# A change to a kernel

A Trainium2 kernel in raw Bass. Each change is traced through the code before it is run; then its result is given, and at the end why.

## The inputs

From the reference program:

~~~python
kernel_name = 'mk_conv_preact_d2_conv_nhwc128_6751e1'
~~~

The reference program's inputs, by name, type and shape:

~~~text
x: float32 [1, 512, 512, 128]
L0_conv_Wa1: float32 [128, 16]
L0_conv_ba1: float32 [16]
L0_conv_Wa2: float32 [128, 16]
L0_conv_ba2: float32 [16]
L0_conv_Wb1: float32 [128, 16]
L0_conv_bb1: float32 [16]
L0_conv_Wb2: float32 [128, 16]
L0_conv_bb2: float32 [16]
L0_conv_ln2_g: float32 [16]
L0_conv_ln2_b: float32 [16]
L0_conv_Wg: float32 [128, 128]
L0_conv_bg: float32 [128]
L0_conv_Wz: float32 [16, 128]
L0_conv_bz: float32 [128]
L1_conv_mask: float32 [1, 512, 512]
L1_conv_ln1_w: float32 [128]
L1_conv_ln1_b: float32 [128]
L1_conv_pi_w: float32 [128, 128]
L1_conv_pi_b: float32 [128]
L1_conv_gi_w: float32 [128, 128]
L1_conv_gi_b: float32 [128]
L1_conv_ln2_w: float32 [64]
L1_conv_ln2_b: float32 [64]
L1_conv_po_w: float32 [128, 64]
L1_conv_po_b: float32 [128]
L1_conv_go_w: float32 [128, 64]
L1_conv_go_b: float32 [128]
~~~

## The kernel

This version passes the check below. Parts that the changes do not touch are left out, as marked.

~~~python
import concourse.bass as bass
from concourse import mybir
from contextlib import ExitStack
FP32 = mybir.dt.float32
BF16 = mybir.dt.bfloat16
FP16 = mybir.dt.float16
ALU = mybir.AluOpType
ACT = mybir.ActivationFunctionType
AX = mybir.AxisListType
P = 128
BANK = 512
GN_EPS = 1e-5
LN_EPS = 1e-5
# ... lines 14 to 18 left out
    def sbuf(self, name, shape, dtype=FP32):
        return self.stack.enter_context(self.nc.sbuf_tensor(f"{self.tag}_{name}", shape, dtype))
    def psum(self, name, shape, dtype=FP32):
        return self.stack.enter_context(self.nc.psum_tensor(f"{self.tag}_{name}", shape, dtype))
    def sem(self, name):
        handle = self.nc.alloc_semaphore(name=f"{self.tag}_{name}")
        self.handles.append(handle)
        return handle
# ... lines 27 to 30 left out
    def sems(self, name, n):
        return [self.sem(f"{name}{i}") for i in range(n)]
# ... lines 33 to 50 left out
        loaded, built, turned, kept = s.sem("loaded"), s.sem("built"), s.sem("turned"), s.sem("kept")
        biased, centred, done = s.sem("biased"), s.sem("centred"), s.sem("done")
        rounded = s.sem("rounded")
# ... lines 54 to 193 left out
def norm_from_moments(nc, s, block, K, moments, moments_ready):
    var, deviation = s.sbuf("gn_var", [P, 1]), s.sbuf("gn_dev", [P, 1])
    chain, var_ready, dev_ready = s.sem("gn_chain"), s.sem("gn_var_ready"), s.sem("gn_dev_ready")
# ... lines 197 to 214 left out
def stage1_statistics(nc, K, W, x, N, ahead):
    T, BY_ACT = 128, 6
    BY_DVE = 32 - BY_ACT
    chunks = N * N // P // T
    x_v = x.rearrange("(p n t) c -> n p t c", p=P, t=T)
    with ExitStack() as stack:
        s = Scope(nc, stack, "s1")
        xt = s.sbuf("xt", [P, 2, T, P])
        loaded = s.sems("loaded", 2)
# ... lines 224 to 231 left out
        sums, total = s.sbuf("sums", [P, 2, BY_ACT, chunks]), s.sbuf("total", [P, 2, BY_ACT])
        mv = s.sbuf("mv", [P, BY_DVE, 2])
        square = s.sbuf("square", [P, BY_DVE])
# ... lines 235 to 237 left out
        summed, reduced = s.sem("summed"), s.sem("reduced")
# ... lines 239 to 309 left out
def gates_input(nc, stack, x, N):
# ... lines 311 to 313 left out
    CB = N // P
    x_v = x.rearrange("(i p q) c -> p i q c", q=CB, p=P)
    e.xt = s.sbuf("xt", [P, e.GROUPS, e.U, CB, P])
    e.loaded = s.sems("loaded", e.GROUPS)
# ... lines 318 to 321 left out
def stage2_gates(nc, K, ahead, ab_d, N):
    CB, U, GROUPS, SLOTS = N // P, ahead.U, ahead.GROUPS, 3
    xt, loaded, load = ahead.xt, ahead.loaded, ahead.load
# ... lines 325 to 329 left out
    with ExitStack() as stack:
        s = Scope(nc, stack, "s2")
        high, low = s.sbuf("high", [P, GROUPS, U, N], FP16), s.sbuf("low", [P, GROUPS, U, N], FP16)
        first, gate = s.sbuf("first", [P, 2, N]), s.sbuf("gate", [P, 2, N])
        ab = s.sbuf("ab", [P, 2, 3, N])
# ... lines 335 to 337 left out
        stored = s.sems("stored", 2)
        shifted, folded, turned, rounded, rest_ready, done, opened, gated, sig = [
            s.sem(n) for n in ("shifted", "folded", "turned", "rounded", "rest_ready", "done", "opened", "gated", "sig")]
        @block_of(nc)
        def _(block):
            @block.sync
            def _(sp):
# ... lines 345 to 347 left out
                def store(r, half, n=3):
                    sp.wait_ge(sig, r * GROUPS + (3 * half + n + 2))
                    sp.dma_start(ab_v[:, bass.ds(r * GROUPS + 3 * half, n), :], ab[:, half, 0:n, :]).then_inc(stored[half], 16)
# ... lines 351 to 365 left out
            def _(pe):
# ... lines 367 to 370 left out
                def turn(r, g, h):
                    k, n = g % GROUPS, (2 * g + h) % SLOTS
                    if h == 0:
                        pe.wait_ge(loaded[k], (r + g // GROUPS) * 16 + 16)
                    pe.wait_ge(rest_ready, r * PAIRS + (2 * g + h + 1))
                    for j in range(2):
                        for q in range(CB):
                            last = pe.transpose(x_ps[:, n, j, q * P:(q + 1) * P], xt[:, k, 2 * h + j, q, :], K.ident[:])
                    last.then_inc(turned, 1)
                def product(r, g, m):
# ... lines 381 to 385 left out
                    half = slice(32 * m, 32 * m + 32)
# ... lines 387 to 398 left out
                for g in range(2):
                    for h in range(2):
                        turn(0, g, h)
                for m in range(2):
                    product(0, 0, m)
# ... lines 404 to 409 left out
            def _(act):
                act.sem_inc(sig, 2)
                act.sem_inc(opened, 1)
                def round_high(r, g, h):
                    act.wait_ge(turned, r * PAIRS + (2 * g + h + 1))
                    if h == 0:
                        act.wait_ge(done, r * PAIRS + (2 * g + 2))
                    act.activation(high[:, g % GROUPS, 2 * h:2 * h + 2, :], x_ps[:, (2 * g + h) % SLOTS, :, 0:N], ACT.Copy,
                                   scale=K.gn_scale[:]).then_inc(rounded, 1)
                def open_first(r, g):
                    act.wait_ge(done, r * PAIRS + (2 * g + 1 + 2 * GROUPS))
                    act.wait_ge(gated, r * GROUPS + (g + 1))
                    act.activation(first[:, g % 2, :], p_ps[:, 0, 0:N], ACT.Identity, bias=bias[:, 0:1]).then_inc(opened, 1)
                def sigmoid(r, g):
                    k = g % GROUPS
                    act.wait_ge(gated, r * GROUPS + (g + 1 + 2))
                    if k % 3 == 0:
                        act.wait_ge(stored[k // 3], (r + g // GROUPS) * 16 + 16)
                    act.activation(ab[:, k // 3, k % 3, :], gate[:, g % 2, :], ACT.Sigmoid).then_inc(sig, 1)
                def step(r, g, end=None):
                    sigmoid(r, g)
                    if end is None or g + 3 < end:
                        round_high(r, g + 3, 0)
                    if end is None or g + 2 < end:
                        open_first(r, g + 2)
                    if end is None or g + 3 < end:
                        round_high(r, g + 3, 1)
                for g in range(2):
                    for h in range(2):
                        round_high(0, g, h)
                act.wait_ge(folded, 2)
                open_first(0, 0)
                round_high(0, 2, 0)
                open_first(0, 1)
                round_high(0, 2, 1)
# ... lines 445 to 451 left out
            def _(dve):
                dve.sem_inc(rest_ready, SLOTS)
                dve.sem_inc(gated, 2)
                for m in range(2):
                    dve.wait_ge(shifted, m + 1)
                    dve.tensor_tensor(bias[:, m:m + 1], p_ps[:, m, 0:1], K.bias4[:, m:m + 1], ALU.add).then_inc(folded, 1)
                dve.wait_ge(folded, 2)
                def rest(r, g, h):
                    dve.wait_ge(rounded, r * PAIRS + (2 * g + h + 1))
                    dve.scalar_tensor_tensor(low[:, g % GROUPS, 2 * h:2 * h + 2, :], x_ps[:, (2 * g + h) % SLOTS, :, 0:N], K.gn_scale[:],
                                             high[:, g % GROUPS, 2 * h:2 * h + 2, :], ALU.mult, ALU.subtract).then_inc(rest_ready, 1)
                def multiply(r, g):
# ... lines 464 to 466 left out
                    dve.scalar_tensor_tensor(gate[:, g % 2, :], p_ps[:, 1, 0:N], bias[:, 1:2], first[:, g % 2, :],
                                             ALU.add, ALU.mult).then_inc(gated, 1)
                def step(r, g, end=None):
                    multiply(r, g)
                    if end is None or g + 2 < end:
                        for h in range(2):
                            rest(r, g + 2, h)
                for g in range(2):
                    for h in range(2):
                        rest(0, g, h)
                with dve.Fori(0, REPS - 1) as r:
                    for g in range(GROUPS):
                        step(r, g)
# ... lines 480 to 671 stand in the diff
    x_v = x.rearrange("(i p q) c -> p i q c", q=CB, p=P)
    with ExitStack() as stack:
        s = Scope(nc, stack, "s4")
        xt = s.sbuf("xt", [P, GROUPS, U, CB, P])
        zt = s.sbuf("zt", [P, GROUPS, U, N], FP16)
        xT = s.sbuf("xT", [P, 8, N])
        g = s.sbuf("g", [P, 2, N])
        gz = s.sbuf("gz", [P, 4, N])
        x1T = s.sbuf("x1T", [P, GROUPS, U, N])
        stats = s.sbuf("stats", [P, N, 6])
        mv = s.sbuf("mv", [P, 2])
        pair = s.sbuf("pair", [P, 2])
        Wg = s.sbuf("Wg", [P, P])
        bg = s.sbuf("bg", [P, 1])
        x_ps = s.psum("x_ps", [P, 4, BANK])
        g_ps = s.psum("g_ps", [P, 2, BANK])
        z_ps = s.psum("z_ps", [P, 2, BANK])
        loaded, z_loaded, stored = s.sems("loaded", GROUPS), s.sems("z_loaded", GROUPS), s.sems("stored", GROUPS)
        turned, kept, g_prod, z_prod, sig, mixed, added, counted = [
            s.sem(n) for n in ("turned", "kept", "g_prod", "z_prod", "sig", "mixed", "added", "counted")]
        padded, folded, shifted, moments_ready, chain = s.sem("padded"), s.sem("folded"), s.sem("shifted"), s.sem("moments_ready"), s.sem("chain")
        @block_of(nc)
        def _(block):
# ... lines 695 to 697 left out
            def _(sp):
                def load_x(r, n):
                    for k in (0, 2):
                        sp.dma_start(xt[:, n, k:k + 2, :, :], x_v[:, bass.ds(r * ROWS + (U * n + k), 2)]).then_inc(loaded[n], 16)
                def load_z(r, n):
                    for k in range(2):
                        sp.dma_start(zt[32 * k:32 * k + 32, n, :, :], z_d[:, bass.ds(r * ROWS + U * n, U), :]).then_inc(z_loaded[n], 16)
                def group(r, n):
                    sp.wait_ge(turned, r * ROWS + (U * n + U))
# ... lines 707 to 709 left out
                for n in range(GROUPS):
                    sp.sem_inc(stored[n], 16)
# ... lines 712 to 716 left out
                for n in range(GROUPS):
                    sp.wait_ge(stored[n], ahead.BODY // ROWS * 16 + 16)
                for k in range(ahead.GROUPS):
                    ahead.load(sp, 0, k)
                for n in range(GROUPS):
                    sp.wait_ge(stored[n], N // ROWS * 16 + 16)
            @block.tensor
            def _(pe):
                pe.matmul(g_ps[:, 0, 0:1], K.Wg[:], K.gn_shift[:], start=True, stop=True).then_inc(shifted, 1)
                pe.wait_ge(folded, 2)
                pe.wait_ge(padded, 1)
                def turn(r, i):
                    r, i = r + i // ROWS, i % ROWS
                    if i % U == 0:
                        pe.wait_ge(loaded[i // U], r * 32 + 32)
                    pe.wait_ge(kept, r * ROWS + (i + 1))
                    for q in range(CB):
                        last = pe.transpose(x_ps[:, i % 4, q * P:(q + 1) * P], xt[:, i // U, i % U, q, :], K.ident[:])
                    last.then_inc(turned, 1)
                def step(r, i, last=False):
# ... lines 737 to 739 left out
                    pe.matmul(z_ps[:, i % 2, 0:N], K.Wz[:], zt[:, i // U, i % U, :], start=True, stop=True).then_inc(z_prod, 1)
                    pe.wait_ge(kept, r * ROWS + (i + 5))
                    pe.matmul(g_ps[:, i % 2, 0:N], Wg[:], xT[:, i % 8, :], start=True, stop=True).then_inc(g_prod, 1)
                    if not (last and i + 4 >= ROWS):
                        turn(r, i + 4)
                for i in range(4):
                    turn(0, i)
# ... lines 747 to 755 left out
            def _(act):
                act.sem_inc(kept, 4)
                def keep(r, i):
                    act.wait_ge(turned, r * ROWS + (i + 1))
                    act.wait_ge(added, r * ROWS + (i + 1))
                    act.activation(xT[:, i % 8, :], x_ps[:, i % 4, 0:N], ACT.Identity).then_inc(kept, 1)
                def store(r, n):
                    act.wait_ge(added, r * ROWS + (U * n + U + 8))
                    act.dma_start(x1_d[bass.ds(r * ROWS + U * n, U)].rearrange("i p j -> p i j"), x1T[:, n, :, :]).then_inc(stored[n], 16)
# ... lines 765 to 838 left out
    e.loaded = s.sems("loaded", e.GROUPS)
# ... lines 840 to 843 left out
def stage5_project(nc, K, ahead, mask, mask_d, h_d, N):
    CB, BODY, U = N // P, ahead.BODY, ahead.U
    xt, loaded, load = ahead.xt, ahead.loaded, ahead.load
    PAIRS, GROUPS, REPS = BODY // 2, BODY // U, N // BODY
    BLOCK, HS = 8, 4
    LEAD = 12
    with ExitStack() as stack:
# ... lines 851 to 860 left out
        parts = s.sbuf("parts", [P, 2, 2, 32], FP16)
# ... lines 862 to 868 left out
        stored, mask_loaded = s.sems("stored", HS), s.sems("mask_loaded", 2)
        mask_in, mask_turned, mask_kept, selected = [s.sem(n) for n in ("mask_in", "mask_turned", "mask_kept", "selected")]
        eps_ready = s.sem("eps_ready")
        affined, turned, counted, chain, dev_ready, parts_ready, parts_turned, rows_ready = [
            s.sem(n) for n in ("affined", "turned", "counted", "chain", "dev_ready", "parts_ready", "parts_turned", "rows_ready")]
        spread, scaled, rounded, rest_ready, g_done, p_done, sig, h_ready, masked = [
            s.sem(n) for n in ("spread", "scaled", "rounded", "rest_ready", "g_done", "p_done", "sig", "h_ready", "masked")]
        @block_of(nc)
        def _(block):
# ... lines 878 to 908 left out
            def _(act):
# ... lines 910 to 915 left out
                def deviation(r, b):
                    act.wait_ge(counted, r * BODY + (16 * b + 18))
                    if not (isinstance(r, int) and r + b == 0):
                        act.wait_ge(chain, r * 4 + 2 * b)
                    spreads = stats[:, b % 2, :, :, :, :].rearrange("p t n a (e k) -> p (t n a e) k", k=3)
                    act.activation(dev[:], spreads[:, :, 2], ACT.Sqrt, bias=eps[:], scale=1.0 / P).then_inc(dev_ready, 1)
# ... lines 922 to 924 left out
                def round_high(r, n):
                    act.wait_ge(scaled, r * PAIRS + (n + 1 + PAIRS))
                    act.wait_ge(p_done, r * PAIRS + (n + 1))
                    act.activation(high[:, n % 4, :, :], xc[:, n % 4, :, :], ACT.Identity).then_inc(rounded, 1)
# ... lines 929 to 959 left out
            def _(pool):
                def rest(r, n):
                    pool.wait_ge(rounded, r * PAIRS + (n + 1))
                    pool.tensor_tensor(low[:, n % 4, :, :], xc[:, n % 4, :, :], high[:, n % 4, :, :], ALU.subtract).then_inc(rest_ready, 1)
# ... lines 964 to 997 left out
                def invert(r, b):
                    dve.wait_ge(dev_ready, r * 2 + (b + 1))
                    dve.reciprocal(rstd[:], dev[:]).then_inc(chain, 1)
# ... lines 1001 to 1049 left out
                def turn(r, n):
                    if n % 2 == 0:
                        pe.wait_ge(affined, r * GROUPS + (n // 2 + 1))
                    for row in range(2 * n, 2 * n + 2):
                        pe.wait_ge(counted, r * BODY + (row + 1))
                        for q in range(CB):
                            last = pe.transpose(x_ps[:, row % 2, q * P:(q + 1) * P],
                                                xt[:, row // U % GROUPS, row % U, q * P:(q + 1) * P], K.ident[:])
                        last.then_inc(turned, 1)
# ... lines 1059 to 1105 left out
def stage6_triangles(nc, K, h_d, mask_d, y_d, r_d, N, ahead):
    RB, D, HALF, GROUP = N // P, 64, 32, 4
    REPS = HALF // GROUP
    UNITS = (2 * RB, RB)
    SLOTS = ((), (0, 1, 2, 3), (4, 5, 6), (7,))
    y_v = y_d.rearrange("(p b) d j -> d p b j", b=RB)
    h_v = h_d.rearrange("(m b) c j -> c m b j", b=RB)
    with ExitStack() as stack:
        s = Scope(nc, stack, "s6")
        at, bt = s.sbuf("at", [P, GROUP, RB, N]), s.sbuf("bt", [P, GROUP, RB, N])
        mask = s.sbuf("mask", [P, 2, N])
        ab = s.sbuf("ab", [P, 2, 2, 2, RB, N], FP16)
        y = s.sbuf("y", [P, GROUP, RB, N])
        total, total2 = s.sbuf("total", [P, RB, N]), s.sbuf("total2", [P, RB, N])
        parts = s.sbuf("parts", [P, RB, 2, N], FP16)
        y_ps = s.psum("y_ps", [P, RB, BANK])
        t_ps = s.psum("t_ps", [P, 4, BANK])
        loaded, stored = s.sems("loaded", GROUP), s.sems("stored", GROUP)
        mask_loaded, hidden, turned, rounded, rest_ready = [
            s.sem(n) for n in ("mask_loaded", "hidden", "turned", "rounded", "rest_ready")]
        zeroed, product, copied, summed, squared, summed2, chain, scaled, var_ready, dev_ready, inverted, part_ready, parts_ready, parts_stored = [
            s.sem(n) for n in ("zeroed", "product", "copied", "summed", "squared", "summed2", "chain", "scaled", "var_ready", "dev_ready",
                               "inverted", "part_ready", "parts_ready", "parts_stored")]
# ... lines 1129 to 1144 left out
        def _(block):
# ... lines 1146 to 1151 left out
                def store(t, r, u):
                    sp.wait_ge(copied, number(t, r, u) * RB + RB)
                    sp.dma_start(y_v[bass.ds(number(t, r, u), 1)].rearrange("a p b j -> (a p) b j"), y[:, u, :, :]).then_inc(stored[u], 16)
# ... lines 1155 to 1193 left out
            def _(pe):
                pe.sem_inc(summed2, RB)
                def turn(t, r, u, v):
                    operand, q = (at, bt)[v // RB], v % RB
                    pe.wait_ge(hidden, number(t, r, u) * 2 + (v // RB + 1))
                    if not (isinstance(r, int) and r == 0 and u == 0 and v < 4):
                        pe.wait_ge(rest_ready, units(t, r, u, v - 3))
                    for b in range(RB):
                        last = pe.transpose(t_ps[:, v % 4, b * P:(b + 1) * P], operand[:, u, b, q * P:(q + 1) * P], K.ident[:])
                    last.then_inc(turned, 1)
                def channel(t, r, u):
                    after = following(t, r, u)
                    pe.wait_ge(rest_ready, units(t, r, u, UNITS[t]))
                    for ib in range(RB):
                        pe.wait_ge(summed2, number(t, r, u) * RB + (ib + 1))
                        terms = [(kb, a, b) for kb in range(RB) for a, b in ((0, 0), (0, 1), (1, 0))]
# ... lines 1210 to 1220 left out
            def _(act):
                def round_high(t, r, u, v):
                    if t == 0:
                        act.wait_ge(turned, units(t, r, u, v + 1))
                        act.activation(ab[:, u % 2, v // RB, 0, v % RB, :], t_ps[:, v % 4, 0:N], ACT.Copy).then_inc(rounded, 1)
                    else:
                        m, half = v // 2, slice(v % 2 * 2, v % 2 * 2 + 2)
                        if v % 2 == 0:
                            act.wait_ge(hidden, number(t, r, u) * 2 + (m + 1))
                        act.activation(ab[:, u % 2, m, 0, half, :], (at, bt)[m][:, u, half, :], ACT.Copy).then_inc(rounded, 1)
                def square(n, ib):
                    act.wait_ge(summed, n)
                    act.activation(y_ps[:, ib, 0:N], y_ps[:, ib, 0:N], ACT.Square).then_inc(squared, 1)
                def channel(t, r, u):
                    after = following(t, r, u)
                    act.wait_ge(stored[u], r * 16 + (REPS * 16 * t + 16))
                    first = number(t, r, u) * RB + 1
# ... lines 1238 to 1266 left out
            def _(dve):
# ... lines 1268 to 1270 left out
                def rest(t, r, u, v):
                    dve.wait_ge(rounded, units(t, r, u, v + 1))
                    if t == 0:
                        dve.tensor_tensor(ab[:, u % 2, v // RB, 1, v % RB, :], t_ps[:, v % 4, 0:N], ab[:, u % 2, v // RB, 0, v % RB, :],
                                          ALU.subtract).then_inc(rest_ready, 1)
                    else:
                        m, half = v // 2, slice(v % 2 * 2, v % 2 * 2 + 2)
                        dve.tensor_tensor(ab[:, u % 2, m, 1, half, :], (at, bt)[m][:, u, half, :], ab[:, u % 2, m, 0, half, :],
                                          ALU.subtract).then_inc(rest_ready, 1)
# ... lines 1280 to 1282 left out
                def channel(t, r, u):
                    after = following(t, r, u)
                    first = number(t, r, u) * RB + 1
# ... lines 1286 to 1321 left out
    e.loaded = s.sems("x_loaded", e.GROUPS)
# ... lines 1323 to 1326 left out
def stage7_layer1(nc, K, y_d, r_d, ahead, out, N):
    CB, PAIRS, U = N // P, 8, ahead.U
# ... lines 1329 to 1333 left out
    with ExitStack() as stack:
# ... lines 1335 to 1347 left out
        y_loaded, stored = s.sems("y_loaded", GROUPS), s.sems("stored", GROUPS)
        spread, scaled, rounded, rest_ready, g_done, p_done, sig, mixed, added, turned, kept = [
            s.sem(n) for n in ("spread", "scaled", "rounded", "rest_ready", "g_done", "p_done", "sig", "mixed", "added", "turned", "kept")]
        @block_of(nc)
        def _(block):
# ... lines 1353 to 1368 left out
            def _(pe):
# ... lines 1370 to 1377 left out
                def product(dst, weights, n):
# ... lines 1379 to 1389 left out
                def turn(r, n):
                    pe.wait_ge(added, r * PAIRS + (n + 5))
                    for j in range(2):
                        pe.wait_ge(kept, r * (2 * PAIRS) + (2 * n + j + 1))
                        for q in range(CB):
                            last = pe.transpose(o_ps[:, j, q * P:(q + 1) * P], oT[:, n % 4, j, q * P:(q + 1) * P], K.ident[:])
                        last.then_inc(turned, 1)
# ... lines 1397 to 1412 left out
            def _(dve):
# ... lines 1414 to 1416 left out
                def scale(r, n):
# ... lines 1418 to 1420 left out
                def rest(r, n):
                    dve.wait_ge(rounded, r * PAIRS + (n + 1))
                    dve.tensor_tensor(low[:, n % 4, :], yn[:, n % 4, :], high[:, n % 4, :], ALU.subtract).then_inc(rest_ready, 1)
# ... lines 1424 to 1449 left out
            def _(act):
                act.sem_inc(sig, 1)
                act.sem_inc(kept, 2)
                def round_high(r, n):
                    act.wait_ge(scaled, r * PAIRS + (n + 3))
                    act.wait_ge(p_done, r * PAIRS + (n + 1))
                    act.activation(high[:, n % 4, :], yn[:, n % 4, :], ACT.Identity).then_inc(rounded, 1)
# ... lines 1457 to 1460 left out
                def keep(r, n):
                    if n % 2 == 0:
                        act.wait_ge(stored[n // 2], r * 16 + 16)
                    for j in range(2):
                        act.wait_ge(turned, r * (2 * PAIRS) + (2 * n + j + 9))
                        act.activation(ot[:, n // 2, 2 * (n % 2) + j, :, :], o_ps[:, j, 0:N].rearrange("p (q c) -> p q c", c=P),
                                       ACT.Identity).then_inc(kept, 1)
                def store(r, k):
                    act.wait_ge(kept, r * (2 * PAIRS) + (U * k + U + 2))
                    act.dma_start(out_v[:, bass.ds(r * (2 * PAIRS) + U * k, U)], ot[:, k, :, :, :]).then_inc(stored[k], 16)
                def step(r, n, last=False):
                    if not (last and n + 2 >= PAIRS):
                        open_gate(r, n + 2)
                    if not (last and n + 4 >= PAIRS):
                        round_high(r, n + 4)
                    keep(r, n)
                    if n % 2 == 1:
                        store(r, n // 2)
                for n in range(4):
                    round_high(0, n)
# ... lines 1481 to 1487 left out
                for k in range(GROUPS):
                    act.wait_ge(stored[k], REPS * 16 + 16)
            @block.gpsimd
            def _(pool):
                pool.sem_inc(added, 4)
                with pool.Fori(0, REPS) as r:
                    for n in range(PAIRS):
# ... lines 1495 to 1497 left out
                        pool.wait_ge(turned, r * (2 * PAIRS) + (2 * n + 2))
                        pool.tensor_tensor(oT[:, n % 4, :, :], gated[:, n % 4, :, :],
                                           x1t[:, n // 2, 2 * (n % 2):2 * (n % 2) + 2, :], ALU.add).then_inc(added, 1)
class Constants:
    pass
def pair_layers(nc, x, W, out):
    N = x.shape[0]
    x_flat = x.rearrange("i j c -> (i j) c")
    out_flat = out.rearrange("i j c -> (i j) c")
    RB = N // P
    ab_d = nc.dram_tensor("ab_d", [N, 32, N], FP32, kind="Internal").ap()
    z_d = nc.dram_tensor("z_d", [32, N, N], FP16, kind="Internal").ap()
# ... lines 1510 to 1512 left out
    y_d = nc.dram_tensor("y_d", [N, 64, N], FP32, kind="Internal").ap()
    r_d = nc.dram_tensor("r_d", [N, 2, N], FP16, kind="Internal").ap()
    with ExitStack() as stack:
        s = Scope(nc, stack, "k")
        K = Constants()
        K.ident, K.ident_h = s.sbuf("ident", [P, P]), s.sbuf("ident_h", [P, P], FP16)
        K.group_mean = s.sbuf("group_mean", [P, P])
        K.select32, K.halves = s.sbuf("select32", [P, 32], FP16), s.sbuf("halves", [4, P], FP16)
        K.mean_col = s.sbuf("mean_col", [P, 1])
        K.Wab_high, K.Wab_low = s.sbuf("Wab_high", [P, 64], FP16), s.sbuf("Wab_low", [P, 64], FP16)
        K.Wab4, K.bias4 = s.sbuf("Wab4", [P, 2, P]), s.sbuf("bias4", [P, 2])
        K.Wg, K.bg = s.sbuf("Wg", [P, P]), s.sbuf("bg", [P, 1])
# ... lines 1525 to 1531 stand in the diff
            stage2_gates(nc, K, gates, ab_d, N)
        stage3_triangle(nc, K, ab_d, z_d, N)
        with ExitStack() as inputs:
            rows = project_input(nc, inputs, x1_d, N)
            stage4_layer0(nc, K, x_flat, z_d, x1_d, N, rows)
            stage5_project(nc, K, rows, W["mask"], mask_d, h_d, N)
        with ExitStack() as inputs:
            rows = layer1_input(nc, inputs, x1_d, N)
            stage6_triangles(nc, K, h_d, mask_d, y_d, r_d, N, rows)
            stage7_layer1(nc, K, y_d, r_d, rows, out_flat, N)
_WEIGHTS = {
    "Wa1": "L0_conv_Wa1", "ba1": "L0_conv_ba1", "Wa2": "L0_conv_Wa2", "ba2": "L0_conv_ba2",
# ... lines 1544 to 1550 left out
def kernel(**inputs):
# ... lines 1552 to 1556 left out
    def give(name, array):
        array = np.ascontiguousarray(array)
        arrays[f"in_{name}"] = array
        return nc.dram_tensor(f"in_{name}", array.shape, FP32, kind="ExternalInput").ap()
# ... lines 1561 to 1567 left out
~~~

## The check

Each version is built for the chip and then run in the instruction-level simulator with its race detector on. The run must end, and the outputs must be finite and agree with the reference within bounds. A version can fail by a data race, a semaphore race, a deadlock, NaN or inf, wrong values, a read of memory that it has not written, or a refusal by the build. The simulator fills memory that was never written with NaN and refuses most reads of bytes that still belong to an earlier tile.

## Change 1, to the kernel above

~~~diff
--- before.py
+++ after.py
@@ -480,192 +480,248 @@
                 for g in range(TAIL):
                     step(REPS - 1, g, TAIL)
 def stage3_triangle(nc, K, ab_d, z_d, N):
-    RB, C, SLOTS = N // P, 16, 3
-    UNITS, CHUNK = 2 * RB, C // 2
-    AFTER = ((4, 5), (0, 1, 6), (2, 3, 7), ())
-    ORDER = (4, 5, 0, 1, 6, 2, 3, 7)
-    a_v = ab_d.rearrange("(b p) c k -> c p b k", p=P)
+    RB, C, ZS, CHUNK, TERMS = N // P, 16, 24, 2, ((0, 0), (0, 1), (1, 0))
+    CHUNKS, LATER, STEPS = C // CHUNK, C - 1, RB * C
+    NORM, ROUND, SPLIT = (4, 5, 7, 8, 10, 11, 13, 14), (5, 6, 8, 9, 11, 12, 14, 15), (6, 7, 9, 10, 12, 13, 15, 16)
+    a_v = ab_d.rearrange("(n p) c k -> n c p k", p=P)
     b_v = ab_d.rearrange("(p b) c k -> c p b k", b=RB)
-    z_v = z_d.rearrange("(h c) (b p) j -> h b p c j", h=2, p=P)
+    z_v = z_d.rearrange("(h c) (n p) j -> h n p c j", h=2, p=P)
     with ExitStack() as stack:
         s = Scope(nc, stack, "s3")
-        raw = s.sbuf("raw", [P, SLOTS, RB, N])
-        ab = s.sbuf("ab", [P, 2, 2, 2, RB, N], FP16)
-        z = s.sbuf("z", [P, C, RB, N])
-        total, total2 = s.sbuf("total", [P, RB, N]), s.sbuf("total2", [P, RB, N])
-        parts = ab[:].rearrange("p x m h k j -> p (x m h k) j").rearrange("p (x h c) j -> p x h c j", x=2, h=2)
-        def square(c, n):
-            return z[:, C - 1, 2 + n % 2, :] if c + 1 < C else raw[:, 2, n % 2, :]
-        z_ps = s.psum("z_ps", [P, RB, BANK])
-        t_ps = s.psum("t_ps", [P, 4, BANK])
-        loaded, stored = s.sems("loaded", SLOTS), s.sems("stored", 2)
-        turned, rounded, rest_ready, product, taken, squared, summed, summed2 = [
-            s.sem(n) for n in ("turned", "rounded", "rest_ready", "product", "taken", "squared", "summed", "summed2")]
-        zeroed, meant, scaled, var_ready, dev_ready, inverted, cleared, normed, z_rounded, z_split = [
-            s.sem(n) for n in ("zeroed", "meant", "scaled", "var_ready", "dev_ready", "inverted", "cleared", "normed", "z_rounded", "z_split")]
+        b = s.sbuf("b", [P, C, 2, RB, N], FP16)
+        parts = s.sbuf("parts", [P, 2, 2, CHUNK, N], FP16)
+        raw_a = s.sbuf("raw_a", [P, 3, N])
+        a = s.sbuf("a", [P, 3, 2, N], FP16)
+        z = s.sbuf("z", [P, ZS, N])
+        raw_b = z[:, C:C + 2 * RB, :].rearrange("p (s b) j -> p s b j", b=RB)
+        square = s.sbuf("square", [P, N])
+        total, total2 = s.sbuf("total", [P, N]), s.sbuf("total2", [P, N])
+        z_ps = s.psum("z_ps", [P, 3, BANK])
+        t_ps = s.psum("t_ps", [P, 3, BANK])
+        mean_ps, dev_ps = s.psum("mean_ps", [P, BANK]), s.psum("dev_ps", [P, BANK])
+        a_loaded, b_loaded, stored = s.sems("a_loaded", 3), s.sems("b_loaded", 2), s.sems("stored", 2)
+        turned, a_rounded, a_rest, b_rounded, b_rest, product, based, taken = [
+            s.sem(n) for n in ("turned", "a_rounded", "a_rest", "b_rounded", "b_rest", "product", "based", "taken")]
+        squared, summed, summed2, meant, scaled, var_ready, dev_ready, cleared, inverted = [
+            s.sem(n) for n in ("squared", "summed", "summed2", "meant", "scaled", "var_ready", "dev_ready", "cleared", "inverted")]
+        normed, z_rounded, z_split = s.sem("normed"), s.sem("z_rounded"), s.sem("z_split")
+        def later(g):
+            return LATER * (g // C) + g % C
+        def chunk_of(n, k):
+            first = (C * n + CHUNK * k) % ZS
+            return z[:, first:first + CHUNK, :]
+        def due_before(g):
+            return max(1, min(CHUNKS * (g // C), (g - ZS) // CHUNK + 1))
+        def due(step, table):
+            return [(step // C - 1 - e, k) for e in (0, 1) for k, at in enumerate(table)
+                    if at == step % C + C * e and 0 <= step // C - 1 - e < RB - 1]
         @block_of(nc)
         def _(block):
             @block.sync
             def _(sp):
-                for n in range(2 * C):
-                    c, m = n // 2, n % 2
-                    before = n - SLOTS
-                    if before >= 0 and before % 2 == 0:
-                        sp.wait_ge(turned, RB * (before // 2 + 1))
-                    elif before >= 0:
-                        sp.wait_ge(rest_ready, UNITS * (before // 2 + 1))
-                    src = (a_v[c], b_v[C + c])[m]
-                    sp.dma_start(raw[:, n % SLOTS, :, :], src).then_inc(loaded[n % SLOTS], 16)
-                for k in range(2 * RB):
-                    ib, half = k // 2, slice(CHUNK * (k % 2), CHUNK * (k % 2) + CHUNK)
-                    sp.wait_ge(z_rounded, k + 1)
-                    sp.dma_start(z_v[0, ib][:, half, :], parts[:, k % 2, 0, :, :]).then_inc(stored[k % 2], 16)
-                    sp.wait_ge(z_split, k + 1)
-                    sp.dma_start(z_v[1, ib][:, half, :], parts[:, k % 2, 1, :, :]).then_inc(stored[k % 2], 16)
-                for k in range(2):
-                    sp.wait_ge(stored[k], RB * 32)
+                def store(n, k):
+                    j = CHUNKS * n + k
+                    channels = slice(CHUNK * k, CHUNK * k + CHUNK)
+                    for h, ready in ((0, z_rounded), (1, z_split)):
+                        sp.wait_ge(ready, j + 1)
+                        sp.dma_start(z_v[h, n][:, channels, :],
+                                     parts[:, j % 2, h, :, :]).then_inc(stored[j % 2], 16)
+                for g in range(STEPS):
+                    if g < C:
+                        if g >= 2:
+                            sp.wait_ge(b_rest, g - 1)
+                        sp.dma_start(raw_b[:, g % 2, :, :], b_v[C + g]).then_inc(b_loaded[g % 2], 16)
+                    if g >= 3:
+                        sp.wait_ge(turned, g - 2)
+                    sp.dma_start(raw_a[:, g % 3, :], a_v[g // C, g % C]).then_inc(a_loaded[g % 3], 16)
+                    for n, k in due(g - 6, SPLIT):
+                        store(n, k)
+                for step in range(STEPS - 6, STEPS + 1):
+                    for n, k in due(step, SPLIT):
+                        store(n, k)
+                for k in range(CHUNKS):
+                    store(RB - 1, k)
+                for x in range(2):
+                    sp.wait_ge(stored[x], RB * CHUNKS // 2 * 32)
             @block.tensor
             def _(pe):
-                def turn(c, q):
-                    n = 2 * c
-                    if q == 0:
-                        pe.wait_ge(loaded[n % SLOTS], n // SLOTS * 16 + 16)
-                    if c:
-                        pe.wait_ge(rest_ready, UNITS * (c - 1) + ORDER.index(q) + 1)
-                    for b in range(RB):
-                        last = pe.transpose(t_ps[:, q, b * P:(b + 1) * P], raw[:, n % SLOTS, b, q * P:(q + 1) * P], K.ident[:])
+                def turn(g):
+                    pe.wait_ge(a_loaded[g % 3], g // 3 * 16 + 16)
+                    if g >= 3:
+                        pe.wait_ge(a_rest, g - 2)
+                    for q in range(RB):
+                        last = pe.transpose(t_ps[:, g % 3, q * P:(q + 1) * P], raw_a[:, g % 3, q * P:(q + 1) * P], K.ident[:])
                     last.then_inc(turned, 1)
-                for q in range(RB):
-                    turn(0, q)
-                for c in range(C):
-                    pe.wait_ge(rest_ready, UNITS * (c + 1))
-                    for ib in range(RB):
-                        if c:
-                            pe.wait_ge(taken, RB * (c - 1) + (ib + 1))
-                        terms = [(kb, a, b) for kb in range(RB) for a, b in ((0, 0), (0, 1), (1, 0))]
-                        for m, (kb, a, b) in enumerate(terms):
-                            last = pe.matmul(z_ps[:, ib, 0:N], ab[:, c % 2, 0, a, kb, ib * P:(ib + 1) * P], ab[:, c % 2, 1, b, kb, :],
-                                             start=m == 0, stop=m == len(terms) - 1)
-                        last.then_inc(product, 1)
-                        if c + 1 < C and ib + 1 < RB:
-                            for v in AFTER[ib + 1]:
-                                if v < RB:
-                                    turn(c + 1, v)
+                for g in range(2):
+                    turn(g)
+                for g in range(STEPS):
+                    if g + 2 < STEPS:
+                        turn(g + 2)
+                    pe.wait_ge(a_rest, g + 1)
+                    pe.wait_ge(b_rest, min(g, C - 1) + 1)
+                    before = g - 3
+                    if before >= 0 and before % C == 0:
+                        pe.wait_ge(based, before // C + 1)
+                    elif before >= 0:
+                        pe.wait_ge(taken, later(before))
+                    terms = [(q, x, y) for q in range(RB) for x, y in TERMS]
+                    for m, (q, x, y) in enumerate(terms):
+                        last = pe.matmul(z_ps[:, g % 3, 0:N], a[:, g % 3, x, q * P:(q + 1) * P], b[:, g % C, y, q, :],
+                                         start=m == 0, stop=m == len(terms) - 1)
+                    last.then_inc(product, 1)
             @block.scalar
             def _(act):
-                def round_high(c, v):
-                    if c >= 2 and v == ORDER[0]:
-                        act.wait_ge(product, RB * (c - 1))
-                    if v < RB:
-                        act.wait_ge(turned, RB * c + v + 1)
-                        src = t_ps[:, v, 0:N]
-                    else:
-                        n = 2 * c + 1
-                        if v == RB:
-                            act.wait_ge(loaded[n % SLOTS], n // SLOTS * 16 + 16)
-                        src = raw[:, n % SLOTS, v % RB, :]
-                    act.activation(ab[:, c % 2, v // RB, 0, v % RB, :], src, ACT.Copy).then_inc(rounded, 1)
-                def take_square(c, ib):
-                    n = RB * (c - 1) + ib
-                    act.wait_ge(taken, RB * c + ib + 1)
+                def round_a(g):
+                    act.wait_ge(turned, g + 1)
+                    if g >= 3:
+                        act.wait_ge(product, g - 2)
+                    act.activation(a[:, g % 3, 0, :], t_ps[:, g % 3, 0:N], ACT.Copy).then_inc(a_rounded, 1)
+                def round_b(c):
+                    act.wait_ge(b_loaded[c % 2], c // 2 * 16 + 16)
+                    act.activation(b[:, c, 0, :, :], raw_b[:, c % 2, :, :], ACT.Copy).then_inc(b_rounded, 1)
+                def take_base(g):
+                    n = g // C
+                    act.wait_ge(product, g + 1)
+                    if n == 1:
+                        act.wait_ge(b_rest, C)
                     if n >= 2:
-                        act.wait_ge(summed2, n - 1)
-                    act.activation(square(c, n), z[:, c, ib, :], ACT.Square).then_inc(squared, 1)
-                for v in ORDER:
-                    round_high(0, v)
-                for c in range(C):
-                    for ib in range(RB):
-                        if c + 1 < C:
-                            for v in AFTER[ib]:
-                                round_high(c + 1, v)
-                        if c and ib:
-                            take_square(c, ib - 1)
-                        if c == 0:
-                            act.wait_ge(product, ib + 1)
-                            act.activation(z[:, 0, ib, :], z_ps[:, ib, 0:N], ACT.Copy).then_inc(taken, 1)
-                    if c:
-                        take_square(c, RB - 1)
-                for ib in range(RB):
-                    act.wait_ge(summed, RB * (C - 2) + ib + 1)
-                    act.wait_ge(summed2, RB * (C - 1) - 1 + ib // 2)
-                    act.activation(raw[:, 0, ib, :], total[:, ib, :], ACT.Square, scale=1.0 / C).then_inc(meant, 1)
-                    act.wait_ge(var_ready, ib + 1)
-                    act.activation(raw[:, 1, ib, :], total2[:, ib, :], ACT.Sqrt).then_inc(dev_ready, 1)
-                def round_z(k):
-                    act.wait_ge(normed, k + 1)
-                    if k >= 2:
-                        act.wait_ge(stored[k % 2], k // 2 * 32)
-                    act.activation(parts[:, k % 2, 0, :, :], z[:, CHUNK * (k % 2):CHUNK * (k % 2) + CHUNK, k // 2, :],
-                                   ACT.Copy).then_inc(z_rounded, 1)
-                for k in range(2 * RB):
-                    round_z(k)
+                        act.wait_ge(z_split, CHUNKS * (n - 2) + (ZS - C) // CHUNK + 1)
+                    act.activation(z[:, g % ZS, :], z_ps[:, g % 3, 0:N], ACT.Copy).then_inc(based, 1)
+                def take_square(g):
+                    m = later(g)
+                    act.wait_ge(taken, m)
+                    if m >= 2:
+                        act.wait_ge(summed2, m - 1)
+                    act.activation(square[:], z[:, g % ZS, :], ACT.Square).then_inc(squared, 1)
+                def mean_square(n):
+                    act.wait_ge(summed, LATER * (n + 1))
+                    if n:
+                        act.wait_ge(var_ready, n)
+                    act.activation(mean_ps[:, 0:N], total[:], ACT.Square, scale=1.0 / C).then_inc(meant, 1)
+                def deviation(n):
+                    act.wait_ge(var_ready, n + 1)
+                    if n:
+                        act.wait_ge(normed, CHUNKS * n)
+                    act.activation(dev_ps[:, 0:N], total2[:], ACT.Sqrt).then_inc(dev_ready, 1)
+                def round_z(n, k):
+                    j = CHUNKS * n + k
+                    act.wait_ge(normed, j + 1)
+                    if j >= 2:
+                        act.wait_ge(stored[j % 2], j // 2 * 32)
+                    act.activation(parts[:, j % 2, 0, :, :], chunk_of(n, k), ACT.Copy).then_inc(z_rounded, 1)
+                round_b(0)
+                for g in range(2):
+                    round_a(g)
+                for g in range(STEPS):
+                    n, c = g // C, g % C
+                    if g + 2 < STEPS:
+                        round_a(g + 2)
+                    if g + 1 < C:
+                        round_b(g + 1)
+                    if c == 0:
+                        take_base(g)
+                    if g and (g - 1) % C:
+                        take_square(g - 1)
+                    if n and c == 1:
+                        mean_square(n - 1)
+                    if n and c == 2:
+                        deviation(n - 1)
+                    for block_n, k in due(g, ROUND):
+                        round_z(block_n, k)
+                take_square(STEPS - 1)
+                mean_square(RB - 1)
+                deviation(RB - 1)
+                for k in range(CHUNKS):
+                    round_z(RB - 1, k)
             @block.gpsimd
             def _(pool):
-                pool.memset(total[:], 0.0).then_inc(zeroed, 1)
-                pool.memset(total2[:], 0.0).then_inc(zeroed, 1)
-                pool.wait_ge(zeroed, 2)
-                for c in range(1, C):
-                    for ib in range(RB):
-                        n = RB * (c - 1) + ib
-                        pool.wait_ge(taken, RB * c + ib + 1)
-                        if c > 1:
-                            pool.wait_ge(summed, n - 3)
-                        pool.tensor_tensor(total[:, ib, :], total[:, ib, :], z[:, c, ib, :], ALU.add).then_inc(summed, 1)
-                        pool.wait_ge(squared, n + 1)
-                        if c > 1:
-                            pool.wait_ge(summed2, n - 3)
-                        pool.tensor_tensor(total2[:, ib, :], total2[:, ib, :], square(c, n), ALU.add).then_inc(summed2, 1)
+                for g in range(STEPS):
+                    n, c, m = g // C, g % C, later(g)
+                    if c == 0:
+                        continue
+                    pool.wait_ge(taken, m)
+                    if c == 1:
+                        if n:
+                            pool.wait_ge(meant, n)
+                        pool.tensor_copy(total[:], z[:, g % ZS, :]).then_inc(summed, 1)
+                        pool.wait_ge(squared, m)
+                        if n:
+                            pool.wait_ge(dev_ready, n)
+                        pool.tensor_copy(total2[:], square[:]).then_inc(summed2, 1)
+                    else:
+                        pool.wait_ge(summed, m - 1)
+                        pool.tensor_tensor(total[:], total[:], z[:, g % ZS, :], ALU.add).then_inc(summed, 1)
+                        pool.wait_ge(squared, m)
+                        pool.wait_ge(summed2, m - 1)
+                        pool.tensor_tensor(total2[:], total2[:], square[:], ALU.add).then_inc(summed2, 1)
             @block.vector
             def _(dve):
-                def rest(c, v):
-                    dve.wait_ge(rounded, UNITS * c + ORDER.index(v) + 1)
-                    src = t_ps[:, v, 0:N] if v < RB else raw[:, (2 * c + 1) % SLOTS, v % RB, :]
-                    dve.tensor_tensor(ab[:, c % 2, v // RB, 1, v % RB, :], src, ab[:, c % 2, v // RB, 0, v % RB, :],
-                                      ALU.subtract).then_inc(rest_ready, 1)
-                for v in ORDER:
-                    rest(0, v)
-                for c in range(C):
-                    for ib in range(RB):
-                        if c + 1 < C:
-                            for v in AFTER[ib]:
-                                rest(c + 1, v)
-                        if c:
-                            dve.wait_ge(taken, ib + 1)
-                            dve.wait_ge(product, RB * c + ib + 1)
-                            if c + 1 == C and ib >= 2:
-                                dve.wait_ge(summed2, RB * (C - 2))
-                            dve.tensor_tensor(z[:, c, ib, :], z_ps[:, ib, 0:N], z[:, 0, ib, :], ALU.subtract).then_inc(taken, 1)
-                def variance(ib):
-                    dve.wait_ge(summed2, RB * (C - 2) + ib + 1)
-                    dve.tensor_scalar(total2[:, ib, :], total2[:, ib, :], 1.0 / C, LN_EPS, ALU.mult, ALU.add).then_inc(scaled, 1)
-                    dve.wait_ge(scaled, ib + 1)
-                    dve.wait_ge(meant, ib + 1)
-                    dve.tensor_tensor(total2[:, ib, :], total2[:, ib, :], raw[:, 0, ib, :], ALU.subtract).then_inc(var_ready, 1)
-                def invert(ib):
-                    dve.wait_ge(taken, RB * (C - 1) + ib + 1)
-                    dve.memset(z[:, 0, ib, :], 0.0).then_inc(cleared, 1)
-                    dve.wait_ge(dev_ready, ib + 1)
-                    dve.reciprocal(total[:, ib, :], raw[:, 1, ib, :]).then_inc(inverted, 1)
-                def normalize(k):
-                    ib, part = k // 2, z[:, CHUNK * (k % 2):CHUNK * (k % 2) + CHUNK, k // 2, :]
-                    dve.wait_ge(inverted, ib + 1)
-                    dve.wait_ge(cleared, ib + 1)
-                    dve.tensor_tensor(part, part, total[:, ib:ib + 1, :].to_broadcast([P, CHUNK, N]), ALU.mult).then_inc(normed, 1)
-                def split(k):
-                    dve.wait_ge(z_rounded, k + 1)
-                    dve.tensor_tensor(parts[:, k % 2, 1, :, :], z[:, CHUNK * (k % 2):CHUNK * (k % 2) + CHUNK, k // 2, :],
-                                      parts[:, k % 2, 0, :, :], ALU.subtract).then_inc(z_split, 1)
-                for ib in range(RB):
-                    variance(ib)
-                for ib in range(2):
-                    invert(ib)
-                for ib in range(RB):
-                    normalize(2 * ib)
-                    normalize(2 * ib + 1)
-                    if ib + 2 < RB:
-                        invert(ib + 2)
-                    split(2 * ib)
-                    split(2 * ib + 1)
+                def rest_a(g):
+                    dve.wait_ge(a_rounded, g + 1)
+                    dve.tensor_tensor(a[:, g % 3, 1, :], t_ps[:, g % 3, 0:N], a[:, g % 3, 0, :], ALU.subtract).then_inc(a_rest, 1)
+                def rest_b(c):
+                    dve.wait_ge(b_rounded, c + 1)
+                    dve.tensor_tensor(b[:, c, 1, :, :], raw_b[:, c % 2, :, :], b[:, c, 0, :, :], ALU.subtract).then_inc(b_rest, 1)
+                def take(g):
+                    n = g // C
+                    dve.wait_ge(product, g + 1)
+                    dve.wait_ge(based, n + 1)
+                    if n:
+                        dve.wait_ge(z_split, due_before(g))
+                    dve.tensor_tensor(z[:, g % ZS, :], z_ps[:, g % 3, 0:N], z[:, C * n % ZS, :], ALU.subtract).then_inc(taken, 1)
+                def variance(n):
+                    dve.wait_ge(summed2, LATER * (n + 1))
+                    dve.tensor_scalar(total2[:], total2[:], 1.0 / C, LN_EPS, ALU.mult, ALU.add).then_inc(scaled, 1)
+                    dve.wait_ge(scaled, n + 1)
+                    dve.wait_ge(meant, n + 1)
+                    dve.tensor_tensor(total2[:], total2[:], mean_ps[:, 0:N], ALU.subtract).then_inc(var_ready, 1)
+                def clear_base(n):
+                    dve.wait_ge(taken, LATER * (n + 1))
+                    dve.memset(z[:, C * n % ZS, :], 0.0).then_inc(cleared, 1)
+                def invert(n):
+                    dve.wait_ge(dev_ready, n + 1)
+                    dve.reciprocal(dev_ps[:, 0:N], dev_ps[:, 0:N]).then_inc(inverted, 1)
+                def normalize(n, k):
+                    dve.wait_ge(inverted, n + 1)
+                    dve.wait_ge(cleared, n + 1)
+                    part = chunk_of(n, k)
+                    dve.tensor_tensor(part, part, dev_ps[:, 0:N].rearrange("p (a j) -> p a j", a=1).to_broadcast([P, CHUNK, N]), ALU.mult).then_inc(normed, 1)
+                def split(n, k):
+                    j = CHUNKS * n + k
+                    dve.wait_ge(z_rounded, j + 1)
+                    dve.tensor_tensor(parts[:, j % 2, 1, :, :], chunk_of(n, k), parts[:, j % 2, 0, :, :], ALU.subtract).then_inc(z_split, 1)
+                rest_b(0)
+                for g in range(2):
+                    rest_a(g)
+                for g in range(STEPS):
+                    n, c = g // C, g % C
+                    if g + 2 < STEPS:
+                        rest_a(g + 2)
+                    if g + 1 < C:
+                        rest_b(g + 1)
+                    if c:
+                        take(g)
+                    if n and c == 1:
+                        variance(n - 1)
+                    if n and c == 2:
+                        clear_base(n - 1)
+                    if n and c == 3:
+                        invert(n - 1)
+                    for block_n, k in due(g, SPLIT):
+                        split(block_n, k)
+                    for block_n, k in due(g, NORM):
+                        normalize(block_n, k)
+                for block_n, k in due(STEPS, SPLIT):
+                    split(block_n, k)
+                last = RB - 1
+                variance(last)
+                clear_base(last)
+                invert(last)
+                normalize(last, 0)
+                for k in range(1, CHUNKS):
+                    normalize(last, k)
+                    split(last, k - 1)
+                split(last, CHUNKS - 1)
 def stage4_layer0(nc, K, x, z_d, x1_d, N, ahead):
     CB, ROWS, U = N // P, 16, 4
     GROUPS = ROWS // U
@@ -1525,7 +1581,8 @@
         K.Wz, K.z_bias = s.sbuf("Wz", [P, P], FP16), s.sbuf("z_bias", [P, 1])
         K.Wpi, K.Wgi, K.pi_bias, K.gi_bias = s.sbuf("Wpi", [P, 2, P], FP16), s.sbuf("Wgi", [P, 2, P], FP16), s.sbuf("pi_bias", [P, 1]), s.sbuf("gi_bias", [P, 1])
         K.Wpo, K.Wgo, K.po_bias, K.go_bias = s.sbuf("Wpo", [P, 2, P], FP16), s.sbuf("Wgo", [P, 2, P], FP16), s.sbuf("po_bias", [P, 1]), s.sbuf("go_bias", [P, 1])
-        K.gn_mean, K.gn_scale, K.gn_shift = s.sbuf("gn_mean", [P, 1]), s.sbuf("gn_scale", [P, 1]), s.sbuf("gn_shift", [P, 1])
+        columns = s.sbuf("gn", [P, 4])
+        K.gn_mean, K.gn_scale, K.gn_shift = columns[:, 0:1], columns[:, 1:2], columns[:, 2:3]
         with ExitStack() as inputs:
             gates = gates_input(nc, inputs, x_flat, N)
             stage1_statistics(nc, K, W, x_flat, N, gates)
~~~

### Trace

**1. The diff, hunk by hunk.**
- Stage 3 constants: `ZS` 24, `CHUNK` 2, `CHUNKS` 8, `LATER` 15. N is taken as 512, so `RB` is 4 and `STEPS` is 64. `NORM`, `ROUND` and `SPLIT` become schedule tables.
- Buffers: `b` whole, `parts`, `raw_a` and `a` (3 slots), `z` as a ring of 24 rows, `raw_b` as an alias of `z` rows 16 to 23, and single `square`, `total`, `total2`.
- PSUM: `z_ps` 3, `t_ps` 3, `mean_ps` 1, `dev_ps` 1.
- Semaphores: all new names, among them `based`, `taken`, `z_split`.
- sync, tensor, scalar, gpsimd and vector bodies are rewritten around step `g`.
- Constants: `gn_mean`, `gn_scale`, `gn_shift` become columns of one `[P, 4]` tensor.

**2. Space.** In bytes per partition: `b` 131072, `parts` 8192, `raw_a` 6144, `a` 6144, `z` 49152, and `square`, `total`, `total2` 6144 together. That is 206848. The Trainium skill's SBUF page leaves about 208 KiB, so about 6,000 bytes remain for the constants.

The printed constants are: `ident` 512, `ident_h` 256, `group_mean` 512, `select32` 64, `halves` 256, `Wab_high` and `Wab_low` 256, `Wab4` 1024, `Wg` 512, `Wz` 256, `Wpi`, `Wgi`, `Wpo`, `Wgo` 2048, plus 16 for `gn` and 36 for the small columns. That gives 5748 bytes. About 240 bytes are spare before any padding; a 32-byte pad on the nine small tensors adds 236 and still just fits. Allocations in unseen lines cannot be added. PSUM is 3 + 3 + 1 + 1 = 8 banks, exactly full.

**3. Operand legality.** gpsimd touches `total`, `total2`, `square` and `z`, all SBUF. `variance` and `normalize` each read one PSUM tensor and one SBUF tensor; `take` and `rest_a` likewise. PSUM writes from ACT and DVE are FP32. Nothing illegal appears here.

**4. The a path.** Is a slot reused too early? For g = 3, the load waits `turned` 1, `turn(3)` waits `a_rest` 1, and `round_a(3)` waits `product` 1. Each names the last user of slot 0. For g = 63 the values are 61, 61 and 61, again the work of step 60. `rest_a` waits `a_rounded`, g + 1. These places are ordered.

**5. The b path and its alias.** `raw_b` slot 0 is reloaded at g = 2 after `b_rest` 1, and the last load, g = 15, waits `b_rest` 14, which is c = 13 in slot 1. Row 16 of `z` is first written by `take_base(16)`, which has `act.wait_ge(b_rest, C)`. The takes at 17 and later wait `based` 2, which follows it. So the ring does not overwrite `raw_b` early.

**6. Block 0 products.** `take_base(0)` waits `product` 1 and raises `based` to 1. `take(1)` waits `product` 2 and `based` 1; `n` is 0, so no `z_split` wait is issued. PE at g = 3 waits `based` 1, at g = 4 `taken` later(1) = 1, and at g = 15 `taken` 12. On gpsimd, m runs 1 to 15 with `taken`, `squared` and the chain waits `summed` and `summed2`. `take_square` waits `summed2` m − 1 before overwriting `square`. Block 0 therefore gets through step 15 on every engine.

**7. When does `z_split` first rise?** Its only increment is the `.then_inc(z_split, 1)` in `split`. No `sem_inc` primes it, and `sp.wait_ge(z_split...)` through `store`, with j + 1, assumes a start at zero. `split` in the loop is called by `due(g, SPLIT)`. For step 17 with e = 0 the block is 0 and the table must hold 1; it holds 6 and up. With e = 1 the block is −1, which is rejected. The first match is step 22, where 22 % 16 = 6 and k = 0. Its inputs come at step 20 (`normalize(0, 0)`, `NORM` 4) and step 21 (`round_z(0, 0)`, `ROUND` 5).

**8. Who waits on it, and when?** `take` holds
`if n: dve.wait_ge(z_split, due_before(g))`.
At g = 16, c is 0, so DVE does not call `take`. At g = 17, n is 1. `due_before(17)` is max(1, min(8, (17 − 24)//2 + 1)). Floor division gives −7 // 2 = −4, so the inner value is −3 and the result is 1. DVE must see `z_split` at 1 or more before `take(17)`.

Could a different engine supply that one? The search in step 7 finds only DVE's own `split(0, 0)`, issued at step 22, five steps further along the same in-order queue. Row 17 has no earlier chunk that needed splitting; the floor of 1 creates a wait that the ring does not call for. At g = 24 the formula's 1 would be genuine, since row 0 belongs to chunk 0 and step 22 precedes it.

**9. Does anything get past the block?** DVE stops in front of `take(17)`, with `rest_a(19)` done. `variance(0)`, `clear_base(0)` and `invert(0)` stand behind it, so `normed` stays 0. ACT reaches `mean_square(0)`, whose `summed` 15 is available, then at step 18 `take_square(17)` waits `taken` 16 while the count is 15. gpsimd waits for the same `taken` 16. PE at g = 20 needs `taken` later(17) = 16; its `turn(22)` would first need `a_rest` 20, and DVE has given exactly 20, up to `rest_a(19)`. SP ends on waits for `turned` or `z_rounded`. Every engine is held behind DVE, on any timing.

**10. Remaining places, briefly.** `take_base(32)` waits `z_split` 5, the chunk of old row 8, and `take_base(48)` waits 13, the chunk of step 24. Both match their rows. `deviation(n)` waits for the previous block's `normed`, 8n, before overwriting `dev_ps`. The `K.gn_*` columns keep the shape `[P, 1]`. No earlier failure comes out of these.

**11. Weighing.** The build's space is tight, but the printed sum fits. No race is found in the steps that can execute. The wait at g = 17 for an increment that DVE itself issues at step 22 is certain on every schedule, so the forecast is that the kernel hangs in stage 3.

Verdict before the run: it deadlocks (chance of passing: 3 in 100).

### Result

The version deadlocked.

~~~text
DeadlockException: Deadlock detected!
simulate(): machine quiescent with 7 timeline(s) still parked — deadlock:
  Core 0: DVE waits for an instruction of its own.
  The program has branches, so an instruction said to be still to come may never run.
  Core 0: DVE is stuck at I-4903 (TensorTensor, kernel.py:671): s3_z_split (Sem126) is 0 and must be >= 1. DVE I-4950 (TensorTensor, kernel.py:692) would add 1, but comes 25 instructions after this wait, on the same engine; 31 more instructions would add to it.
  Core 0: ACT is stuck at I-4038 (EventSemaphore, just before kernel.py:595): s3_taken (Sem114) is 15 and must be >= 16. DVE I-4903 (TensorTensor, kernel.py:671) would add 1, but DVE is stuck at it; 44 more instructions would add to it.
  Core 0: PL is stuck at I-4512 (EventSemaphore, just before kernel.py:646): s3_taken (Sem114) is 15 and must be >= 16. DVE I-4903 (TensorTensor, kernel.py:671) would add 1, but DVE is stuck at it; 44 more instructions would add to it.
  Core 0: PE is stuck at I-2988 (EventSemaphore, just before kernel.py:569): s3_a_rest (Sem109) is 20 and must be >= 21. DVE I-4910 (TensorTensor, kernel.py:661) would add 1, but comes 4 instructions after I-4903, where DVE is stuck; 43 more instructions would add to it.
  Core 0: SP is stuck at I-2347 (DMACopy, kernel.py:536): s3_turned (Sem107) is 23 and must be >= 24. PE I-3006 (Matmult, kernel.py:553) would add 1, but comes 17 instructions after I-2988, where PE is stuck; 40 more instructions would add to it.
~~~

## Trying a fix

Steps 7 and 8 of the trace found it: `TensorTensor` I-4903 at kernel.py:671 is `take(17)`, waiting for `s3_z_split` >= 1 at 0, ahead of DVE's own I-4950. The repair must wait only once a ring row is reused, at g = `ZS`; `take_base` already does.

~~~diff
--- before.py
+++ after.py
@@ -667,5 +667,5 @@
                     dve.wait_ge(product, g + 1)
                     dve.wait_ge(based, n + 1)
-                    if n:
+                    if g >= ZS:
                         dve.wait_ge(z_split, due_before(g))
                     dve.tensor_tensor(z[:, g % ZS, :], z_ps[:, g % 3, 0:N], z[:, C * n % ZS, :], ALU.subtract).then_inc(taken, 1)
~~~

Takes 17 to 23 then rely on `based` 2, which follows `b_rest` 16 and frees the `raw_b` alias. Takes 24, 26, 28 and 38 need `z_split` 1, 2, 3 and 8, issued at steps 22, 23, 25 and 32, all earlier on DVE. The delayed stores also clear before `round_z` needs their slots. No space or count changes. The remaining risk is a later race or wrong value that the deadlock hid. Chance of passing: 88 in 100.

The patched version passed the check.

The run confirms that the wait at g = 17 was the only fault the check met; the patched version was not run on a chip. The patch cures the cycle, keeps the 24-row ring and gives up no overlap, because from g = 24 the waits are unchanged. In `due_before` the clamp `max(1, ...)` no longer binds at any g that calls it, and `min(CHUNKS * (g // C), ...)` never did, so both could go.

## Why change 1 failed

A wait that DVE can meet only by an increment issued later on DVE never ends. The rule comes from the code and the message, and the Trainium skill's TensorE page adds that VectorE's queue is strict FIFO. Before the change `z` was `[P, C, RB, N]`, with a row for each channel and block, and the splits ran after all the takes, so no take needed `z_split`.

By that FIFO rule a chip would hang too (not run).

The trace in hindsight. The forecast was right, and steps 7 and 8 decided it. One side remark is false: step 1 calls the semaphore names all new and lists `taken` and `z_split`, but the old stage 3 already had both, with `turned`, `product` and others; `based` is new. The forecast does not rest on it. Step 9 named PE's `taken` 16 at g = 20; the message shows PE parked two waits earlier, at `a_rest` 21, with the `b_rest` wait between. Step 9 left SP open between two waits; the result settles it as `turned` 24. Step 2 could not add unseen allocations; the program was built, so space was no obstacle. Step 8's reading of g = 24 as the first genuine wait is the bound that the patched version uses, and it passed.

To carry over. For each wait, find the increments that can meet it and confirm that they do not all stand behind it, on the waiting engine's own in-order queue or on an engine that itself waits for work behind it. For a ring buffer's reuse wait, check first the steps that touch slots not yet reused, above all where the count is clamped to a minimum.
